# A change to a kernel

A Trainium2 kernel in Tile for eight cores. Each change is traced through the code before it is run; then its result is given, and at the end why.

## The inputs

From the reference program:

~~~python
kernel_name = 'mk_cond_seq_d2_seqx_r2_f1f0e5'
~~~

The reference program's inputs, by name, type and shape, before any split over the cores:

~~~text
x: bfloat16 [4, 1024, 576]
cond_1152: bfloat16 [4, 576]
L0_cond_W_qkv: bfloat16 [576, 1728]
L0_cond_b_qkv: bfloat16 [1728]
L0_cond_W_proj: bfloat16 [576, 576]
L0_cond_b_proj: bfloat16 [576]
L0_cond_W_fc1: bfloat16 [576, 2304]
L0_cond_b_fc1: bfloat16 [2304]
L0_cond_W_fc2: bfloat16 [2304, 576]
L0_cond_b_fc2: bfloat16 [576]
L0_cond_W_ada: bfloat16 [576, 3456]
L0_cond_b_ada: bfloat16 [3456]
L1_cond_P: bfloat16 [576, 64]
L1_cond_W: bfloat16 [2016, 576]
L1_cond_b: bfloat16 [2016]
~~~

## The kernel

This version passes the check below.

~~~python
import numpy as np
import concourse.bass as bass
import concourse.tile as tile
from concourse import mybir
from concourse.kernels.custom_comms.operand import DstId, remote_transfer
from concourse.libnrt import (
    TRN2_NUM_CORES_PER_NODE as NODE,
    PhysicalAddress,
    get_dma_mask_from_physical,
    logical_to_physical_core_id,
)
BF = mybir.dt.bfloat16
F32 = mybir.dt.float32
I32 = mybir.dt.int32
ACT = mybir.ActivationFunctionType
ALU = mybir.AluOpType
AX = mybir.AxisListType
C = 576
H = 16
D = 36
FF = 2304
T = 512
NT = 4
KT = 5
GROUPS = [list(range(8))]
KS = [(k * 128, min(128, C - k * 128)) for k in range(KT)]
def partner_table(node_id_4):
    phys_of = [logical_to_physical_core_id(lg, node_id_4, trn_type="TRN2") for lg in range(NODE)]
    t = {}
    for lg, ps in enumerate(phys_of):
        r = lg % 8
        pd = phys_of[lg - r + (r ^ 1)]
        t[ps] = (pd, get_dma_mask_from_physical(ps, pd))
    return t
PARTNER = [partner_table(0), partner_table(1)]
ALIKE = PARTNER[0] == PARTNER[1]
def partner_of(arm):
    return PARTNER[arm.node_id_4 & 1][arm.pa.phys]
def input_shard_spec():
    return {"x": (("core_a", "core_b"), "hbm", None)}
def kernel(tc, ins, outs):
    nc = tc.nc
    out = outs[0]
    x = ins["x"]
    cond = ins["cond_1152"]
    Wqkv, bqkv = ins["L0_cond_W_qkv"], ins["L0_cond_b_qkv"]
    Wproj, bproj = ins["L0_cond_W_proj"], ins["L0_cond_b_proj"]
    Wfc1, bfc1 = ins["L0_cond_W_fc1"], ins["L0_cond_b_fc1"]
    Wfc2, bfc2 = ins["L0_cond_W_fc2"], ins["L0_cond_b_fc2"]
    Wada, bada = ins["L0_cond_W_ada"], ins["L0_cond_b_ada"]
    P_in, W1, b1 = ins["L1_cond_P"], ins["L1_cond_W"], ins["L1_cond_b"]
    n = 64
    eye = np.eye(128, dtype=np.float32)
    su = np.triu(np.ones((n, n), np.float32), 1)
    consts = np.zeros((128, 128 + 64 * 2), np.float32)
    consts[:, :128] = eye
    consts[:n, 128:192] = su
    consts[:n, 192:256] = su.T
    ctab = nc.inline_tensor(consts, "ctab")
    ii = np.arange(n)
    idx = (ii * (n - 1) - ii * (ii - 1) // 2 - ii).astype(np.int32)[:, None]
    itab = nc.inline_tensor(idx, "itab")
    import contextlib
    es = contextlib.ExitStack()
    with es:
        cst = es.enter_context(tc.sbuf_pool(name="cst", bufs=1))
        wrk = es.enter_context(tc.sbuf_pool(name="wrk", bufs=2))
        psS = es.enter_context(tc.psum_pool(name="psS", bufs=2))
        psO = es.enter_context(tc.psum_pool(name="psO", bufs=2))
        psM = es.enter_context(tc.psum_pool(name="psM", bufs=2))
        def mm(o, l, r, start, stop, **kw):
            nc.tensor.matmul(o, l, r, start=start, stop=stop, **kw)
        pid = nc.sync.partition_id()
        ada = cst.tile([64, 8, 7], F32, name="ada")
        Araw = cst.tile([126, 8, 2], F32, name="Araw")
        QK = cst.tile([128, 2, 8, T], BF, name="QK", tag="big")
        KP = cst.tile([128, 8, T], BF, name="KP")
        QT, KO = QK[:, 0], QK[:, 1]
        VP = cst.tile([128, NT, H, 37], BF, name="VP")
        es_cc = es.enter_context(contextlib.ExitStack())
        cc = es_cc.enter_context(tc.collective(replica_groups=GROUPS, shared_outs=[ada[:], Araw[:], KP[:], VP[:]], sems=8))
        next_sem = iter(cc.sems)
        zeros = {}
        def zt(name, groups):
            t_ = cst.tile([128, groups, 64], F32, name=name)
            nc.gpsimd.memset(t_[:], 0.0)
            return t_
        warm = cst.tile([1, 1], F32, name="warm")
        nc.vector.memset(warm[:], 0.0)
        apid = nc.scalar.partition_id()
        c_sb = cst.tile([4, C], BF, name="c_sb")
        nc.sync.dma_start(out=c_sb[:], in_=cond[:, :])
        x_sb = cst.tile([128, NT, C], BF, name="x_sb")
        xr = x[:, :, :].flatten().rearrange("(t p c) -> p t c", p=128, c=C)
        cf = cst.tile([128, 256], F32, name="cf")
        nc.sync.dma_start(out=cf[:], in_=ctab[:, :])
        for t in range(0, NT, 2):
            nc.sync.dma_start(out=x_sb[:, t:t + 2, :], in_=xr[:, t:t + 2, :])
        Wa = cst.tile([128, KT, 448], BF, name="Wa")
        aoff = nc.s_assert_within(apid * 448 - (apid // 7) * 128, 0, 3008,
                                  skip_runtime_bounds_check_because="the index is in 0..7, so the start is 448 * index or, for index 7, 3008")
        nc.scalar.dma_start(out=Wa[:, 0:4, :], in_=Wada[0:512, bass.ds(aoff, 448)].rearrange("(k p) c -> p k c", p=128))
        nc.scalar.dma_start(out=Wa[0:64, 4, :], in_=Wada[512:576, bass.ds(aoff, 448)])
        nc.scalar.dma_start(out=Wa[64:65, 4, :], in_=bada[:].rearrange("(o c) -> o c", o=1)[:, bass.ds(aoff, 448)])
        P_sb = cst.tile([128, KT, 64], BF, name="P_sb")
        nc.sync.dma_start(out=P_sb[:, 0:4, :], in_=P_in[0:512, :].rearrange("(k p) c -> p k c", p=128))
        nc.sync.dma_start(out=P_sb[0:64, 4, :], in_=P_in[512:576, :])
        def load_w(name, W, b, cols, eng):
            w = cst.tile([128, KT, cols], BF, name=name, tag=name)
            eng.dma_start(out=w[:, 0:4, :], in_=W[0:512, :].rearrange("(k p) c -> p k c", p=128))
            eng.dma_start(out=w[0:64, 4, :], in_=W[512:576, :])
            eng.dma_start(out=w[64:65, 4, :], in_=b[:].rearrange("(o c) -> o c", o=1))
            return w
        Wq = load_w("Wq", Wqkv, bqkv, 3 * C, nc.sync)
        Wv = cst.tile([126, 2, C], BF, name="Wv")
        nc.sync.dma_start(out=Wv[:], in_=W1[bass.ds(pid * 252, 252), :].rearrange("(m p) c -> p m c", p=126))
        WvT = cst.tile([128, KT, 252], BF, name="WvT")
        nc.sync.dma_start(out=WvT[64:65, 4, :], in_=b1[:].rearrange("(o c) -> o c", o=1)[:, bass.ds(pid * 252, 252)])
        idx_sb = cst.tile([64, 1], I32, name="idx_sb")
        nc.sync.dma_start(out=idx_sb[:], in_=itab[:, :])
        Wp = load_w("Wp", Wproj, bproj, C, nc.sync)
        W1s = load_w("W1s", Wfc1, bfc1, FF, nc.sync)
        W2s = cst.tile([128, 18, C], BF, name="W2s")
        nc.sync.dma_start(out=W2s[:], in_=Wfc2[:, :].rearrange("(k p) c -> p k c", p=128))
        b2b = cst.tile([128, C], BF, name="b2b")
        nc.sync.dma_start(out=b2b[:], in_=bfc2[:].partition_broadcast(128))
        idb = cst.tile([128, 128], BF, name="idb")
        nc.vector.tensor_copy(idb[:], cf[:, 0:128])
        idf = cf[0:64, 0:64]
        MU = cf[0:64, 128:192]
        ML = cf[0:64, 192:256]
        nc.scalar.activation(warm[:], warm[:], ACT.Exp)
        psT = psM.tile([128, KT, 4], BF, name="psT", tag="M")
        for k, (k0, kn) in enumerate(KS):
            nc.tensor.transpose(psT[0:kn, k, :], c_sb[:, k0:k0 + kn], idb[0:4, 0:4])
        cT = cst.tile([128, KT, 4], F32, name="cT")
        eT = cst.tile([128, KT, 4], F32, name="eT")
        nc.vector.memset(cT[:, 4, :], 0.0)
        nc.vector.tensor_copy(cT[:, 0:4, :], psT[:, 0:4, :])
        nc.vector.tensor_copy(cT[0:64, 4, :], psT[0:64, 4, :])
        nc.scalar.activation(eT[:], cT[:], ACT.Exp, scale=-1.0)
        nc.vector.tensor_scalar(eT[:], eT[:], 1.0, None, op0=ALU.add)
        nc.vector.reciprocal(eT[:], eT[:])
        sT = cst.tile([128, KT, 4, 2], BF, name="sT")
        for d in range(2):
            nc.vector.tensor_tensor(sT[:, :, :, d], eT[:], cT[:], op=ALU.mult)
        nc.vector.memset(sT[64:65, 4, :, :], 1.0)
        psA = psM.tile([64, 7, 8], F32, name="psA", tag="M")
        for m in range(7):
            for k in range(KT):
                kn = 128 if k < 4 else 65
                mm(psA[:, m, :], Wa[0:kn, k, m * 64:(m + 1) * 64], sT[0:kn, k].rearrange("p a b -> p (a b)"), k == 0, k == KT - 1)
        ada_src = cst.tile([64, 8, 7], F32, name="ada_src")
        nc.vector.tensor_copy(ada_src[:].rearrange("p s m -> p m s"), psA[:])
        rv = next(next_sem)
        inc = cc.remote_dma_broadcast_einops(ada[:], ada_src[:], remote_sem=rv, rearrange="R p S m -> S p R m")
        cc.wait_inc(rv, inc, acquire=[ada[:]])
        adaf = ada[:].rearrange("p r m -> p (r m)")
        mod = cst.tile([128, 6, KT], F32, name="mod")
        for s in range(6):
            for par in range(2):
                nb = 5 - par
                b0 = 9 * s + par
                dst = mod[64 * par:64 * par + 64, s, 0:nb]
                cols = [b if b < 49 else b + 2 for b in range(b0, b0 + 2 * nb, 2)]
                runs = []
                for i, cidx in enumerate(cols):
                    if runs and cidx == runs[-1][1][-1] + 2:
                        runs[-1][1].append(cidx)
                    else:
                        runs.append((i, [cidx]))
                for i0, rr in runs:
                    addc = 1.0 if s in (1, 4) else 0.0
                    nc.vector.tensor_scalar(mod[64 * par:64 * par + 64, s, i0:i0 + len(rr)],
                                            adaf[:, rr[0]:rr[-1] + 1:2], addc, None, op0=ALU.add)
        mhalf = cst.tile([128, 4], F32, name="mhalf")
        nc.gpsimd.memset(mhalf[:], -0.5)
        def norm(srcs, dsts):
            m = len(srcs)
            mv = wrk.tile([128, 4, 2], F32, name="mv")
            for i, src in enumerate(srcs):
                st = wrk.tile([128, 2, 6], F32, name="st", bufs=4)
                for q in range(2):
                    nc.vector.bn_stats(st[:, q, :], src[:, q * 288:(q + 1) * 288])
                nc.vector.bn_aggr(mv[:, i, :], st[:])
            rs = wrk.tile([128, 4], F32, name="rs")
            ve = wrk.tile([128, 4], F32, name="ve")
            nc.vector.tensor_scalar(ve[:, 0:m], mv[:, 0:m, 1], 1e-6, None, op0=ALU.add)
            nc.gpsimd.tensor_tensor(rs[:, 0:m], ve[:, 0:m], mhalf[:, 0:m], op=ALU.pow)
            for i, (src, dst) in enumerate(zip(srcs, dsts)):
                nc.vector.tensor_scalar(dst, src, mv[:, i, 0:1], rs[:, i:i + 1], op0=ALU.subtract, op1=ALU.mult)
        def to_feat(src, dst, sec, tiles, k, use_act):
            k0, kn = KS[k]
            lo, n = tiles[0] * 128, len(tiles) * 128
            ps = psM.tile([128, n], BF, name="psF", tag="M")
            for i, t in enumerate(tiles):
                nc.tensor.transpose(ps[0:kn, i * 128:(i + 1) * 128], src[:, t, k0:k0 + kn], idb[:])
            d = dst[0:kn, k, lo:lo + n]
            if sec is None:
                if use_act:
                    nc.scalar.copy(d, ps[0:kn, :])
                else:
                    nc.vector.tensor_copy(d, ps[0:kn, :])
            elif use_act:
                nc.scalar.activation(d, ps[0:kn, :], ACT.Identity, bias=mod[0:kn, sec, k:k + 1], scale=mod[0:kn, sec + 1, k:k + 1])
            else:
                nc.vector.tensor_scalar(d, ps[0:kn, :], mod[0:kn, sec + 1, k:k + 1], mod[0:kn, sec, k:k + 1], op0=ALU.mult, op1=ALU.add)
        xn = cst.tile([128, NT, C], BF, name="xn", tag="xn")
        for hf in range(2):
            ts = (2 * hf, 2 * hf + 1)
            norm([x_sb[:, t, :] for t in ts], [xn[:, t, :] for t in ts])
        kp = [128, 128, 128, 128, 65]
        sh = {}
        def small(rows=64, cols=64, name="sm", bufs=3):
            return wrk.tile([rows, cols], F32, name=name, bufs=bufs)
        def zt2(name, groups):
            return [zt(name + str(i), groups) for i in range(2)]
        G = zt("G", 2)
        Wcs = zt2("Wc", 3)
        t1 = zt("t1", 1)
        Fl, Fu, Yt = zt("Fl", 2), zt("Fu", 1), zt("Yt", 2)
        P1t = zt("P1t", 2)
        Lts, Ubs = zt2("Lt", 2), zt2("Ub", 2)
        An, Exs, X2s = zt("An", 2), zt2("Ex", 1), zt2("X2", 3)
        def sq(pool_tag, name, groups=1):
            return psM.tile([128, groups, 64], F32, name=name, tag="M")
        def qr_gen():
            psg = psM.tile([64, 64], F32, name="psg", tag="M")
            for k, (k0, kn) in enumerate(KS):
                mm(psg[:], P_sb[0:kn, k, :], P_sb[0:kn, k, :], k == 0, k == KT - 1)
            nc.vector.tensor_copy(G[0:64, 0, :], psg[:])
            dscr = small(name="dscr")
            dia = cst.tile([64, 1], F32, name="dia")
            nc.vector.tensor_tensor(dscr[:], G[0:64, 0, :], idf, op=ALU.mult)
            nc.vector.reduce_sum(dia[:], dscr[:], axis=AX.X)
            nc.vector.tensor_scalar(dia[:], dia[:], 1e-30, None, op0=ALU.max)
            nc.gpsimd.tensor_tensor(dia[:], dia[:], mhalf[0:64, 0:1], op=ALU.pow)
            cur = 0
            for j in range(2):
                nc.vector.tensor_scalar(Wcs[0][0:64, j, :], idf, dia[:, 0:1], None, op0=ALU.mult)
            MLh = cst.tile([64, 64], F32, name="MLh")
            MUh = cst.tile([64, 64], F32, name="MUh")
            idh = cst.tile([64, 64], F32, name="idh")
            nc.vector.tensor_scalar(idh[:], idf, 0.5, None, op0=ALU.mult)
            nc.vector.tensor_tensor(MLh[:], ML, idh[:], op=ALU.add)
            nc.vector.tensor_tensor(MUh[:], MU, idh[:], op=ALU.add)
            yield
            for it in range(5):
                Wc = Wcs[cur]
                ps1 = sq("M", "ps1")
                mm(ps1[:], G[:], Wc[:, 1, :], True, True)
                nc.vector.tensor_copy(t1[0:64, 0, :], ps1[0:64, 0, :])
                yield
                ps2 = sq("M", "ps2")
                mm(ps2[:], Wc[:, 1:3, :], t1[:, 0, :], True, True)
                E = small(name="E")
                nc.vector.tensor_tensor(E[:], ps2[0:64, 0, :], idf, op=ALU.subtract)
                nc.vector.tensor_tensor(Fl[0:64, 0, :], E[:], MLh[:], op=ALU.mult)
                nc.vector.tensor_tensor(Fu[0:64, 0, :], E[:], MUh[:], op=ALU.mult)
                Yp = small(name="Yp")
                nc.vector.tensor_tensor(Yp[:], idf, Fu[0:64, 0, :], op=ALU.subtract)
                yield
                ps3 = sq("M", "ps3")
                mm(ps3[:], Fl[:], Fu[:, 0, :], True, True)
                nc.vector.tensor_tensor(Yt[0:64, 0, :], Yp[:], ps3[0:64, 0, :], op=ALU.add)
                yield
                ps4 = sq("M", "ps4", 2)
                mm(ps4[:, 0, :], Yt[:], Wc[:, 0, :], True, True)
                mm(ps4[:, 1, :], Wc[:, 0:2, :], Yt[:, 0, :], True, True)
                cur ^= 1
                nc.vector.tensor_copy(Wcs[cur][0:64, 0:2, :], ps4[0:64])
                yield
            Wc = Wcs[cur]
            sh["newton"] = True
            P1f = cst.tile([64, 64], F32, name="P1f")
            nc.vector.tensor_copy(P1f[:], P_sb[0:64, 0, :])
            pst = psM.tile([64, 64], F32, name="pst", tag="M")
            nc.tensor.transpose(pst[:], P1f[:], idf)
            nc.vector.tensor_copy(P1t[0:64, 0, :], pst[:])
            yield
            psq = sq("M", "psq", 2)
            mm(psq[:, 0, :], P1t[:], Wc[:, 1, :], True, True)
            mm(psq[:, 1, :], Wc[:, 1:3, :], P1t[:, 0, :], True, True)
            Qq = cst.tile([64, 2, 64], F32, name="Qq")
            nc.vector.tensor_copy(Qq[:], psq[0:64])
            yield
            rec_u = None
            NSW = 10
            for it in range(NSW):
                Lt, Ub = Lts[it % 2], Ubs[it % 2]
                Ln_, Un = Lts[(it + 1) % 2], Ubs[(it + 1) % 2]
                if it == 0:
                    Rz = Qq
                else:
                    Rz = wrk.tile([64, 2, 64], F32, name="Rz")
                    psc = sq("M", "psc", 2)
                    mm(psc[:, 0, :], Lt[:], Ub[:, 0, :], True, True)
                    mm(psc[:, 1, :], Ub[:], Lt[:, 0, :], True, True)
                    nc.vector.tensor_tensor(Rz[:], Qq[:], psc[0:64], op=ALU.subtract)
                yield
                ds = small(name="ds")
                dq = wrk.tile([64, 1], F32, name="dq")
                nc.vector.tensor_tensor(ds[:], Rz[:, 0, :], idf, op=ALU.mult)
                nc.vector.reduce_sum(dq[:], ds[:], axis=AX.X)
                sg = wrk.tile([64, 1], F32, name="sg", bufs=4)
                nc.vector.tensor_scalar(sg[:], dq[:], 0.0, 0.5, op0=ALU.is_ge, op1=ALU.subtract)
                ud = wrk.tile([64, 1], F32, name="ud", bufs=4)
                nc.vector.tensor_scalar(ud[:], sg[:], 2.0, dq[:, 0:1], op0=ALU.mult, op1=ALU.add)
                if it < NSW - 1:
                    tu = small(name="tu")
                    nc.vector.tensor_tensor(tu[:], Rz[:, 0, :], MU, op=ALU.mult)
                    nc.vector.scalar_tensor_tensor(Un[0:64, 0, :], idf, ud[:, 0:1], tu[:], op0=ALU.mult, op1=ALU.add)
                    rec_n = wrk.tile([64, 1], F32, name="rec_u", bufs=3)
                    nc.vector.reciprocal(rec_n[:], ud[:])
                    if rec_u is None:
                        rec_u = rec_n
                    tl = small(name="tl")
                    nc.vector.tensor_tensor(tl[:], Rz[:, 1, :], MU, op=ALU.mult)
                    if it == 0:
                        nc.vector.tensor_scalar(Ln_[0:64, 0, :], tl[:], rec_u[:, 0:1], None, op0=ALU.mult)
                    else:
                        nc.vector.scalar_tensor_tensor(Ln_[0:64, 0, :], tl[:], rec_u[:, 0:1], Lt[0:64, 0, :], op0=ALU.mult, op1=ALU.add)
                    rec_u = rec_n
                    yield
            sgn = cst.tile([64, 1], F32, name="sgn")
            nc.vector.tensor_scalar(sgn[:], sg[:], -2.0, None, op0=ALU.mult)
            Ws = cst.tile([64, 64], F32, name="Ws")
            nc.vector.tensor_scalar(Ws[:], Wc[0:64, 0, :], sgn[:, 0:1], None, op0=ALU.mult)
            psw = psM.tile([64, 64], F32, name="psw", tag="M")
            nc.tensor.transpose(psw[:], Ws[:], idf)
            WsT = cst.tile([64, 64], BF, name="WsT")
            nc.vector.tensor_copy(WsT[:], psw[:])
            yield
            PT = cst.tile([64, C], BF, name="PT")
            ps = psM.tile([64, C], BF, name="psP", tag="M")
            for k, (k0, kn) in enumerate(KS):
                nc.tensor.transpose(ps[:, k0:k0 + kn], P_sb[0:kn, k, :], idb[0:kn, 0:kn])
            nc.vector.tensor_copy(PT[:], ps[:])
            yield
            U = cst.tile([128, KT, 64], BF, name="U")
            ps = psM.tile([128, KT, 64], F32, name="psU", tag="M")
            for k, (k0, kn) in enumerate(KS):
                mm(ps[0:kn, k, :], PT[:, k0:k0 + kn], WsT[:], True, True)
            nc.vector.tensor_copy(U[:, 0:4, :], ps[:, 0:4, :])
            nc.vector.tensor_copy(U[0:64, 4, :], ps[0:64, 4, :])
            sh["U"] = U
            yield
            UT = cst.tile([64, C], BF, name="UT")
            for h in range(2):
                ps = psM.tile([64, 288], F32, name="psUT", tag="M")
                mm(ps[:], WsT[:], PT[:, 288 * h:288 * h + 288], True, True)
                nc.vector.tensor_copy(UT[:, 288 * h:288 * h + 288], ps[:])
                yield
            sh["UT"] = UT
            yield
        def rot_gen():
            for k, (k0, kn) in enumerate(KS):
                ps = psM.tile([128, 252], BF, name="psW", tag="M")
                for m in range(2):
                    nc.tensor.transpose(ps[0:kn, m * 126:m * 126 + 126], Wv[:, m, k0:k0 + kn], idb[0:126, 0:126])
                nc.vector.tensor_copy(WvT[0:kn, k], ps[0:kn])
                yield
            psv = psM.tile([126, 2, 8], F32, name="psv", tag="M")
            for m in range(2):
                for k in range(KT):
                    mm(psv[:, m, :], WvT[0:kp[k], k, m * 126:m * 126 + 126], sT[0:kp[k], k].rearrange("p a b -> p (a b)"), k == 0, k == KT - 1)
            v_src = cst.tile([126, 8, 2], F32, name="v_src")
            nc.vector.tensor_copy(v_src[:].rearrange("p s m -> p m s"), psv[:])
            inc = cc.remote_dma_broadcast_einops(Araw[:], v_src[:], remote_sem=sem_v, rearrange="R p S m -> S p R m")
            cc.wait_inc(sem_v, inc, acquire=[Araw[:]])
            yield
            yield
            yield
            psvt = psM.tile([16, 126], F32, name="psvt", tag="M")
            nc.tensor.transpose(psvt[:], Araw[:].rearrange("p r m -> p (r m)"), cf[0:126, 0:126])
            vt = cst.tile([16, 126], F32, name="vt")
            nc.vector.tensor_copy(vt[:], psvt[:])
            vd = nc.dram_tensor("vd", [2016], F32)
            nc.sync.dma_start(out=vd[:].rearrange("(a b) -> a b", b=126), in_=vt[:])
            Aup = cst.tile([64, 64], F32, name="Aup")
            nc.vector.memset(Aup[:, 0:1], 0.0)
            nc.gpsimd.indirect_dma_start(out=Aup[:, 1:64], out_offset=None, in_=vd[:].rearrange("(n o) -> n o", o=1),
                                         in_offset=bass.IndirectOffsetOnAxis(ap=idx_sb[:, 0:1], axis=0))
            nc.vector.tensor_tensor(Aup[:], Aup[:], MU, op=ALU.mult)
            for _ in range(6):
                yield
            psa = psM.tile([64, 64], F32, name="psa", tag="M")
            nc.tensor.transpose(psa[:], Aup[:], idf)
            SQ = 6
            DEG = 8
            Ad = small(name="Ad")
            nc.vector.tensor_tensor(Ad[:], psa[:], Aup[:], op=ALU.subtract)
            nc.vector.tensor_scalar(An[0:64, 0, :], Ad[:], 2.0 ** -SQ, None, op0=ALU.mult)
            nc.vector.scalar_tensor_tensor(Exs[0][0:64, 0, :], An[0:64, 0, :], -1.0 / DEG, idf, op0=ALU.mult, op1=ALU.add)
            cur = 0
            yield
            for d in range(DEG - 1, 0, -1):
                ps = sq("M", "pse")
                mm(ps[:], An[:], Exs[cur][:, 0, :], True, True)
                cur ^= 1
                nc.vector.scalar_tensor_tensor(Exs[cur][0:64, 0, :], ps[0:64, 0, :], 1.0 / d, idf, op0=ALU.mult, op1=ALU.add)
                yield
            E = Exs[cur]
            ps = psM.tile([64, 64], F32, name="pset", tag="M")
            nc.tensor.transpose(ps[:], E[0:64, 0, :], idf)
            nc.vector.tensor_copy(X2s[0][0:64, 0, :], E[0:64, 0, :])
            nc.vector.tensor_copy(X2s[0][0:64, 1, :], ps[:])
            yield
            for s in range(SQ):
                X2, Xn = X2s[s % 2], X2s[(s + 1) % 2]
                ps = sq("M", "psx", 2)
                mm(ps[:, 0, :], X2[:, 1:3, :], X2[:, 0, :], True, True)
                mm(ps[:, 1, :], X2[:, 0:2, :], X2[:, 1, :], True, True)
                nc.vector.tensor_copy(Xn[0:64, 0:2, :], ps[0:64])
                yield
            X2 = X2s[SQ % 2]
            while "UT" not in sh:
                yield
            RmT = cst.tile([64, 64], BF, name="RmT")
            nc.vector.tensor_tensor(RmT[:], X2[0:64, 1, :], idf, op=ALU.subtract)
            Mr = cst.tile([64, C], BF, name="Mr")
            for h in range(2):
                ps = psM.tile([64, 288], F32, name="psMr", tag="M")
                mm(ps[:], RmT[:], sh["UT"][:, 288 * h:288 * h + 288], True, True)
                nc.vector.tensor_copy(Mr[:, 288 * h:288 * h + 288], ps[:])
                yield
            sh["Mr"] = Mr
        def gate_gen():
            gb = cst.tile([128, 2, C], BF, name="gb")
            ones = cst.tile([128, 128], BF, name="ones")
            nc.vector.memset(ones[:], 1.0)
            for gi, sec in enumerate((2, 5)):
                for k, (k0, kn) in enumerate(KS):
                    dg = wrk.tile([128, 128], BF, name="dg")
                    nc.vector.tensor_scalar(dg[0:kn, 0:kn], idb[0:kn, 0:kn], mod[0:kn, sec, k:k + 1], None, op0=ALU.mult)
                    ps = psM.tile([128, 128], F32, name="psG", tag="M")
                    mm(ps[:, 0:kn], ones[0:kn, :], dg[0:kn, 0:kn], True, True)
                    nc.vector.tensor_copy(gb[:, gi, k0:k0 + kn], ps[:, 0:kn])
                    yield
            for k in range(KT):
                nc.gpsimd.tensor_tensor(Wp[0:kp[k], k, :], Wp[0:kp[k], k, :], gb[0:kp[k], 0, :], op=ALU.mult)
            for k in range(18):
                nc.gpsimd.tensor_tensor(W2s[:, k, :], W2s[:, k, :], gb[:, 1, :], op=ALU.mult)
                yield
            nc.gpsimd.tensor_tensor(b2b[:], b2b[:], gb[:, 1, :], op=ALU.mult)
            yield
        hT = cst.tile([128, KT, T], BF, name="hT", tag="hT")
        VO = cst.tile([128, NT, H, 37], BF, name="VO")
        O_sb = cst.tile([128, NT, C], BF, name="O_sb")
        OT = cst.tile([128, KT, T], BF, name="OT")
        x1b = cst.tile([128, NT, C], F32, name="x1b")
        xn2 = xn
        nc.gpsimd.memset(VO[:, :, :, 36:37], 1.0)
        nc.gpsimd.memset(hT[64:65, 4, :], 1.0)
        nc.gpsimd.memset(OT[64:65, 4, :], 1.0)
        sem_v = next(next_sem)
        g_qr, g_rot, g_gate = qr_gen(), rot_gen(), gate_gen()
        while "newton" not in sh:
            next(g_qr)
        for k in range(KT):
            to_feat(xn, hT, 0, range(NT), k, k % 2 == 1)
        def qk(p, which):
            dst, base = ((QT, 0), (KO, C))[which]
            ps = psM.tile([128, T], F32, name="psQ", tag="M")
            for k in range(KT):
                for h in range(2):
                    c0 = base + (2 * p + h) * D
                    mm(ps[64 * h:64 * h + 64, :], Wq[0:kp[k], k, c0:c0 + 64], hT[0:kp[k], k, :], k == 0, k == KT - 1)
            nc.vector.tensor_copy(dst[:, p, :], ps[:])
        def vproj(t):
            for h in range(2):
                ps = psM.tile([128, 288], F32, name="psV", tag="M")
                for k in range(KT):
                    mm(ps[:], hT[0:kp[k], k, t * 128:(t + 1) * 128], Wq[0:kp[k], k, 2 * C + 288 * h:2 * C + 288 * h + 288],
                       k == 0, k == KT - 1)
                nc.vector.tensor_copy(VO[:, t, 8 * h:8 * h + 8, 0:36], ps[:].rearrange("p (a d) -> p a d", d=D))
        def exchange(pairs):
            rv = next(next_sem)
            for arm in tc.SwitchCoreId([mybir.EngineType.Pool], n=NODE if ALIKE else 4 * NODE):
                dst, mask = partner_of(arm)
                pa = PhysicalAddress.from_phys(dst)
                engines = [e for e in range(16) if mask >> e & 1]
                share = len(engines) // len(pairs)
                sends = []
                for n_, (d, s) in enumerate(pairs):
                    m = sum(1 << e for e in engines[n_ * share:(n_ + 1) * share])
                    sends.append(remote_transfer(dst_ids=[DstId(rid=pa.rid, pnc=pa.pnc)], dma_engine_mask=m,
                                                 remote_sem=rv.sem, src=s, dst=d))
                cc.remote_dma_fused(sends)
            cc.wait_inc(rv, share * len(pairs), acquire=[d for d, _ in pairs])
        oacc = {}
        def unit(p, hf, own, kt2):
            if (p, hf) not in oacc:
                oacc[p, hf] = psO.tile([128, 2, 2, 37], F32, name="psOa", tag="O")
            oa = oacc[p, hf]
            Ks, Vs = (KO, VO) if own else (KP, VP)
            S = psS.tile([128, 2, 2, 256], F32, name="psS", tag="S")
            for j in range(2):
                kt = 2 * kt2 + j
                for h in range(2):
                    mm(S[:, h, j, :], Ks[64 * h:64 * h + D, p, kt * 128:(kt + 1) * 128], QT[64 * h:64 * h + D, p, hf * 256:hf * 256 + 256],
                       j == 0, True, skip_group_check=True)
            Pt = wrk.tile([128, 2, 2, 256], BF, name="Pt", bufs=4)
            nc.scalar.activation(Pt[:], S[:], ACT.Exp, scale=float(D) ** -0.5)
            for j in range(2):
                for h in range(2):
                    for q in range(2):
                        first = own and kt2 == 0 and j == 0 and h == 0 and q == 0
                        last = (not own) and kt2 == 1 and j == 1 and h == 1 and q == 1
                        mm(oa[:, q, h, :], Pt[:, h, j, q * 128:(q + 1) * 128], Vs[:, 2 * kt2 + j, 2 * p + h, :], first, last, skip_group_check=True)
            if not own and kt2 == 1:
                rec = wrk.tile([128, 2, 2, 1], F32, name="rec")
                nc.vector.reciprocal(rec[:], oa[:, :, :, 36:37])
                nc.vector.tensor_tensor(O_sb[:, 2 * hf:2 * hf + 2, 72 * p:72 * p + 72].rearrange("p q (h d) -> p q h d", h=2), oa[:, :, :, 0:36],
                                        rec[:].broadcast_to([128, 2, 2, 36]), op=ALU.mult)
        def post(hf, act):
            ts = (2 * hf, 2 * hf + 1)
            for k in range(KT):
                to_feat(O_sb, OT, None, ts, k, act and k % 2 == 1)
                yield
            x1s = []
            for t in ts:
                x1 = wrk.tile([128, C], F32, name="x1", bufs=3)
                for h in range(2):
                    ps = psM.tile([128, 288], F32, name="psPr", tag="M")
                    for k in range(KT):
                        mm(ps[:], OT[0:kp[k], k, t * 128:(t + 1) * 128], Wp[0:kp[k], k, 288 * h:288 * h + 288], k == 0, k == KT - 1)
                    nc.vector.tensor_tensor(x1[:, 288 * h:288 * h + 288], ps[:], x_sb[:, t, 288 * h:288 * h + 288], op=ALU.add)
                    yield
                x1s.append(x1)
            norm([x1[:] for x1 in x1s], [xn2[:, t, :] for t in ts])
            for t, x1 in zip(ts, x1s):
                nc.gpsimd.tensor_tensor(x1b[:, t, :], x1[:], b2b[:], op=ALU.add)
            yield
            for k in range(KT):
                to_feat(xn2, h2T, 3, ts, k, act and k % 2 == 1)
                yield
        def step(g, n=1):
            for _ in range(n):
                next(g, None)
        def drain(g):
            for _ in g:
                pass
        def vo_flat(v):
            return v[:].rearrange("p t h d -> p (t h d)")
        def kx(a, b):
            return KP[:, a:b, :].rearrange("p a t -> p (a t)"), KO[:, a:b, :].rearrange("p a t -> p (a t)")
        qk(0, 0)
        qk(0, 1)
        for kt2 in range(2):
            vproj(2 * kt2)
            vproj(2 * kt2 + 1)
            unit(0, 0, True, kt2)
        exchange([kx(0, 1), (vo_flat(VP), vo_flat(VO))])
        qk(1, 0)
        qk(1, 1)
        exchange([kx(1, 2)])
        todo = [(p, w) for p in range(2, 8) for w in range(2)]
        units = []
        units += [(1, 0, True, 0), (1, 0, True, 1)]
        units += [(0, 0, False, 0), (0, 0, False, 1), (1, 0, False, 0), (1, 0, False, 1)]
        for p in range(2, 8):
            units += [(p, 0, o, j) for o in (True, False) for j in range(2)]
        done = 2
        for i, u in enumerate(units):
            unit(*u)
            if todo and u[0] < 8:
                p, w = todo.pop(0)
                qk(p, w)
                if w == 1 and p in (3, 5, 7):
                    exchange([kx(p - 1, p + 1)])
            else:
                step(g_qr)
            step(g_rot)
            step(g_gate)
        h2T = cst.tile([128, KT, T], BF, name="h2T", tag="hT")
        nc.gpsimd.memset(h2T[64:65, 4, :], 1.0)
        g_post = post(0, False)
        n = 0
        for p in range(8):
            for o in (True, False):
                for j in range(2):
                    unit(p, 1, o, j)
                    step(g_qr)
                    step(g_rot)
                    step(g_gate)
                    n += 1
                    if n > 3:
                        step(g_post)
        for g in (g_qr, g_rot, g_gate, g_post):
            drain(g)
        es_cc.close()
        U, Mr = sh["U"], sh["Mr"]
        gT = cst.tile([128, 18, T], BF, name="gT", tag="big")
        evs = [cst.tile([128, 2, 8, C], BF, name="ev0", tag="Wq"), cst.tile([128, 2, 8, C], BF, name="ev1", tag="W1s")]
        cc = es.enter_context(tc.collective(replica_groups=GROUPS, shared_outs=[e[:] for e in evs], sems=4))
        next_sem = iter(cc.sems)
        def fc1(hf, g):
            for m0 in range(0, 18, 4):
                nm = min(4, 18 - m0)
                ps = psS.tile([128, 4, 256], F32, name="psF1", tag="S")
                for j in range(nm):
                    m = m0 + j
                    for k in range(KT):
                        mm(ps[:, j, :], W1s[0:kp[k], k, m * 128:(m + 1) * 128], h2T[0:kp[k], k, hf * 256:hf * 256 + 256], k == 0 and j % 2 == 0, k == KT - 1,
                           skip_group_check=True)
                    step(g)
                nc.scalar.activation(gT[:, m0:m0 + nm, hf * 256:hf * 256 + 256], ps[:, 0:nm, :], ACT.Gelu_apprx_tanh)
        def fc2(t):
            ps = psS.tile([128, 2, 512], F32, name="psF2", tag="S")
            for h in range(2):
                for k in range(18):
                    mm(ps[:, h, 0:288], gT[:, k, t * 128:(t + 1) * 128], W2s[:, k, 288 * h:288 * h + 288], k == 0, k == 17)
            return ps
        def finish(t, ps):
            x2 = wrk.tile([128, C], F32, name="x2")
            nc.vector.tensor_tensor(x2[:].rearrange("p (h c) -> p h c", h=2), ps[:, :, 0:288],
                                    x1b[:, t, :].rearrange("p (h c) -> p h c", h=2), op=ALU.add)
            x2h = wrk.tile([128, C], BF, name="x2h")
            nc.vector.tensor_copy(x2h[:], x2[:])
            yield
            pst2 = psM.tile([128, KT, 128], BF, name="pst2", tag="M")
            for k, (k0, kn) in enumerate(KS):
                nc.tensor.transpose(pst2[0:kn, k, :], x2h[:, k0:k0 + kn], idb[:])
            x2T = wrk.tile([128, KT, 128], BF, name="x2T")
            nc.vector.tensor_copy(x2T[:, 0:4, :], pst2[:, 0:4, :])
            nc.scalar.copy(x2T[0:64, 4, :], pst2[0:64, 4, :])
            yield
            psz = psO.tile([64, 128], F32, name="psz", tag="O")
            for k, (k0, kn) in enumerate(KS):
                mm(psz[:], U[0:kn, k, :], x2T[0:kn, k, :], k == 0, k == KT - 1)
            zT = wrk.tile([64, 128], BF, name="zT")
            nc.vector.tensor_copy(zT[:], psz[:])
            yield
            psr = [psM.tile([128, 288], F32, name="psR", tag="M") for _ in range(2)]
            for h in range(2):
                mm(psr[h][:], zT[:], Mr[:, 288 * h:288 * h + 288], True, True)
            fin = wrk.tile([128, C], BF, name="fin")
            for h in range(2):
                nc.vector.tensor_tensor(fin[:, 288 * h:288 * h + 288], psr[h][:], x2[:, 288 * h:288 * h + 288], op=ALU.add)
            every = evs[t // 2][:, t % 2]
            rv = next(next_sem)
            inc = cc.remote_dma_broadcast_einops(every, fin[:], remote_sem=rv, repeat="R p c -> S p R c")
            cc.wait_inc(rv, inc, acquire=[every])
            ov = out[:, :, :].flatten().rearrange("(r t p c) -> t p r c", r=8, t=NT, p=128)
            nc.sync.dma_start(out=ov[t], in_=every)
        g1 = post(1, True)
        fc1(0, g1)
        drain(g1)
        a0 = fc2(0)
        a1 = fc2(1)
        f0 = finish(0, a0)
        f1 = finish(1, a1)
        def both():
            for g in (f0, f1):
                for _ in g:
                    yield
                yield
        gb_ = both()
        fc1(1, gb_)
        drain(gb_)
        a2 = fc2(2)
        f2 = finish(2, a2)
        a3 = fc2(3)
        drain(f2)
        drain(finish(3, a3))
~~~

## The check

Each version is built for the chip and then run in the instruction-level simulator with its race detector on. The run must end, and the outputs must be finite and agree with the reference within bounds. A version can fail by a data race, a semaphore race, a deadlock, NaN or inf, wrong values, a read of memory that it has not written, or a refusal by the build. The simulator fills memory that was never written with NaN and refuses most reads of bytes that still belong to an earlier tile. Tile gives a tile its slot at its first write; tiles of one tag take their slots in the order in which the code first writes them, while other ready work may be reordered; a deadlock over slots is found when the kernel is built.

## Change 1, to the kernel above

~~~diff
--- before.py
+++ after.py
@@ -66,7 +66,8 @@
         cst = es.enter_context(tc.sbuf_pool(name="cst", bufs=1))
         wrk = es.enter_context(tc.sbuf_pool(name="wrk", bufs=2))
         psS = es.enter_context(tc.psum_pool(name="psS", bufs=2))
-        psO = es.enter_context(tc.psum_pool(name="psO", bufs=2))
+        psO = es.enter_context(tc.psum_pool(name="psO", bufs=1))
+        psC = es.enter_context(tc.psum_pool(name="psC", bufs=1))
         psM = es.enter_context(tc.psum_pool(name="psM", bufs=2))
         def mm(o, l, r, start, stop, **kw):
             nc.tensor.matmul(o, l, r, start=start, stop=stop, **kw)
@@ -94,36 +95,52 @@
         xr = x[:, :, :].flatten().rearrange("(t p c) -> p t c", p=128, c=C)
         cf = cst.tile([128, 256], F32, name="cf")
         nc.sync.dma_start(out=cf[:], in_=ctab[:, :])
-        for t in range(0, NT, 2):
-            nc.sync.dma_start(out=x_sb[:, t:t + 2, :], in_=xr[:, t:t + 2, :])
         Wa = cst.tile([128, KT, 448], BF, name="Wa")
         aoff = nc.s_assert_within(apid * 448 - (apid // 7) * 128, 0, 3008,
                                   skip_runtime_bounds_check_because="the index is in 0..7, so the start is 448 * index or, for index 7, 3008")
         nc.scalar.dma_start(out=Wa[:, 0:4, :], in_=Wada[0:512, bass.ds(aoff, 448)].rearrange("(k p) c -> p k c", p=128))
         nc.scalar.dma_start(out=Wa[0:64, 4, :], in_=Wada[512:576, bass.ds(aoff, 448)])
         nc.scalar.dma_start(out=Wa[64:65, 4, :], in_=bada[:].rearrange("(o c) -> o c", o=1)[:, bass.ds(aoff, 448)])
+        for t in range(0, NT):
+            nc.sync.dma_start(out=x_sb[:, t, :], in_=xr[:, t, :])
+        def load_w(name, W, b, cols, eng, step=4):
+            w = cst.tile([128, KT, cols], BF, name=name, tag=name)
+            load_into(w, W, b, eng, step)
+            return w
+        def load_into(w, W, b, eng, step):
+            for k in range(0, 4, step):
+                eng.dma_start(out=w[:, k:k + step, :], in_=W[128 * k:128 * (k + step), :].rearrange("(k p) c -> p k c", p=128))
+            eng.dma_start(out=w[0:64, 4, :], in_=W[512:576, :])
+            eng.dma_start(out=w[64:65, 4, :], in_=b[:].rearrange("(o c) -> o c", o=1))
+        Wq = load_w("Wq", Wqkv, bqkv, 3 * C, nc.sync, 1)
         P_sb = cst.tile([128, KT, 64], BF, name="P_sb")
         nc.sync.dma_start(out=P_sb[:, 0:4, :], in_=P_in[0:512, :].rearrange("(k p) c -> p k c", p=128))
         nc.sync.dma_start(out=P_sb[0:64, 4, :], in_=P_in[512:576, :])
-        def load_w(name, W, b, cols, eng):
-            w = cst.tile([128, KT, cols], BF, name=name, tag=name)
-            eng.dma_start(out=w[:, 0:4, :], in_=W[0:512, :].rearrange("(k p) c -> p k c", p=128))
-            eng.dma_start(out=w[0:64, 4, :], in_=W[512:576, :])
-            eng.dma_start(out=w[64:65, 4, :], in_=b[:].rearrange("(o c) -> o c", o=1))
-            return w
-        Wq = load_w("Wq", Wqkv, bqkv, 3 * C, nc.sync)
         Wv = cst.tile([126, 2, C], BF, name="Wv")
         nc.sync.dma_start(out=Wv[:], in_=W1[bass.ds(pid * 252, 252), :].rearrange("(m p) c -> p m c", p=126))
         WvT = cst.tile([128, KT, 252], BF, name="WvT")
         nc.sync.dma_start(out=WvT[64:65, 4, :], in_=b1[:].rearrange("(o c) -> o c", o=1)[:, bass.ds(pid * 252, 252)])
         idx_sb = cst.tile([64, 1], I32, name="idx_sb")
         nc.sync.dma_start(out=idx_sb[:], in_=itab[:, :])
-        Wp = load_w("Wp", Wproj, bproj, C, nc.sync)
-        W1s = load_w("W1s", Wfc1, bfc1, FF, nc.sync)
+        Wp = cst.tile([128, KT, C], BF, name="Wp")
+        W1s = cst.tile([128, KT, FF], BF, name="W1s", tag="W1s")
         W2s = cst.tile([128, 18, C], BF, name="W2s")
-        nc.sync.dma_start(out=W2s[:], in_=Wfc2[:, :].rearrange("(k p) c -> p k c", p=128))
         b2b = cst.tile([128, C], BF, name="b2b")
-        nc.sync.dma_start(out=b2b[:], in_=bfc2[:].partition_broadcast(128))
+        def load_late(src):
+            nc.vector.tensor_copy(Wp[0:D, :, 0:1], src.broadcast_to([D, KT, 1]))
+            load_into(Wp, Wproj, bproj, nc.sync, 4)
+        def load_late1(src, lo, hi):
+            nc.vector.tensor_copy(W1s[0:D, lo:hi, 0:1], src.broadcast_to([D, hi - lo, 1]))
+            for k in range(lo, min(hi, 4)):
+                nc.sync.dma_start(out=W1s[:, k, :], in_=Wfc1[128 * k:128 * (k + 1), :])
+            if hi == 5:
+                nc.sync.dma_start(out=W1s[0:64, 4, :], in_=Wfc1[512:576, :])
+                nc.sync.dma_start(out=W1s[64:65, 4, :], in_=bfc1[:].rearrange("(o c) -> o c", o=1))
+        def load_late2(src, lo, hi):
+            nc.vector.tensor_copy(W2s[0:D, lo:hi, 0:1], src.broadcast_to([D, hi - lo, 1]))
+            nc.sync.dma_start(out=W2s[:, lo:hi, :], in_=Wfc2[128 * lo:128 * hi, :].rearrange("(k p) c -> p k c", p=128))
+            if lo == 0:
+                nc.sync.dma_start(out=b2b[:], in_=bfc2[:].partition_broadcast(128))
         idb = cst.tile([128, 128], BF, name="idb")
         nc.vector.tensor_copy(idb[:], cf[:, 0:128])
         idf = cf[0:64, 0:64]
@@ -145,13 +162,15 @@
         for d in range(2):
             nc.vector.tensor_tensor(sT[:, :, :, d], eT[:], cT[:], op=ALU.mult)
         nc.vector.memset(sT[64:65, 4, :, :], 1.0)
-        psA = psM.tile([64, 7, 8], F32, name="psA", tag="M")
-        for m in range(7):
+        psA = psM.tile([128, 4, 8], F32, name="psA", tag="M")
+        for m in range(4):
+            w = min(128, 448 - 128 * m)
             for k in range(KT):
                 kn = 128 if k < 4 else 65
-                mm(psA[:, m, :], Wa[0:kn, k, m * 64:(m + 1) * 64], sT[0:kn, k].rearrange("p a b -> p (a b)"), k == 0, k == KT - 1)
+                mm(psA[0:w, m, :], Wa[0:kn, k, m * 128:m * 128 + w], sT[0:kn, k].rearrange("p a b -> p (a b)"), k == 0, k == KT - 1)
         ada_src = cst.tile([64, 8, 7], F32, name="ada_src")
-        nc.vector.tensor_copy(ada_src[:].rearrange("p s m -> p m s"), psA[:])
+        for par in range(2):
+            nc.vector.tensor_copy(ada_src[:, :, par:7:2].rearrange("p s m -> p m s"), psA[64 * par:64 * par + 64, 0:4 - par, :])
         rv = next(next_sem)
         inc = cc.remote_dma_broadcast_einops(ada[:], ada_src[:], remote_sem=rv, rearrange="R p S m -> S p R m")
         cc.wait_inc(rv, inc, acquire=[ada[:]])
@@ -223,9 +242,9 @@
         Lts, Ubs = zt2("Lt", 2), zt2("Ub", 2)
         An, Exs, X2s = zt("An", 2), zt2("Ex", 1), zt2("X2", 3)
         def sq(pool_tag, name, groups=1):
-            return psM.tile([128, groups, 64], F32, name=name, tag="M")
+            return psC.tile([128, groups, 64], F32, name=name, tag="C")
         def qr_gen():
-            psg = psM.tile([64, 64], F32, name="psg", tag="M")
+            psg = psC.tile([64, 64], F32, name="psg", tag="C")
             for k, (k0, kn) in enumerate(KS):
                 mm(psg[:], P_sb[0:kn, k, :], P_sb[0:kn, k, :], k == 0, k == KT - 1)
             nc.vector.tensor_copy(G[0:64, 0, :], psg[:])
@@ -274,7 +293,7 @@
             sh["newton"] = True
             P1f = cst.tile([64, 64], F32, name="P1f")
             nc.vector.tensor_copy(P1f[:], P_sb[0:64, 0, :])
-            pst = psM.tile([64, 64], F32, name="pst", tag="M")
+            pst = psC.tile([64, 64], F32, name="pst", tag="C")
             nc.tensor.transpose(pst[:], P1f[:], idf)
             nc.vector.tensor_copy(P1t[0:64, 0, :], pst[:])
             yield
@@ -326,19 +345,19 @@
             nc.vector.tensor_scalar(sgn[:], sg[:], -2.0, None, op0=ALU.mult)
             Ws = cst.tile([64, 64], F32, name="Ws")
             nc.vector.tensor_scalar(Ws[:], Wc[0:64, 0, :], sgn[:, 0:1], None, op0=ALU.mult)
-            psw = psM.tile([64, 64], F32, name="psw", tag="M")
+            psw = psC.tile([64, 64], F32, name="psw", tag="C")
             nc.tensor.transpose(psw[:], Ws[:], idf)
             WsT = cst.tile([64, 64], BF, name="WsT")
             nc.vector.tensor_copy(WsT[:], psw[:])
             yield
             PT = cst.tile([64, C], BF, name="PT")
-            ps = psM.tile([64, C], BF, name="psP", tag="M")
+            ps = psC.tile([64, C], BF, name="psP", tag="C")
             for k, (k0, kn) in enumerate(KS):
                 nc.tensor.transpose(ps[:, k0:k0 + kn], P_sb[0:kn, k, :], idb[0:kn, 0:kn])
             nc.vector.tensor_copy(PT[:], ps[:])
             yield
             U = cst.tile([128, KT, 64], BF, name="U")
-            ps = psM.tile([128, KT, 64], F32, name="psU", tag="M")
+            ps = psC.tile([128, KT, 64], F32, name="psU", tag="C")
             for k, (k0, kn) in enumerate(KS):
                 mm(ps[0:kn, k, :], PT[:, k0:k0 + kn], WsT[:], True, True)
             nc.vector.tensor_copy(U[:, 0:4, :], ps[:, 0:4, :])
@@ -347,7 +366,7 @@
             yield
             UT = cst.tile([64, C], BF, name="UT")
             for h in range(2):
-                ps = psM.tile([64, 288], F32, name="psUT", tag="M")
+                ps = psC.tile([64, 288], F32, name="psUT", tag="C")
                 mm(ps[:], WsT[:], PT[:, 288 * h:288 * h + 288], True, True)
                 nc.vector.tensor_copy(UT[:, 288 * h:288 * h + 288], ps[:])
                 yield
@@ -355,12 +374,12 @@
             yield
         def rot_gen():
             for k, (k0, kn) in enumerate(KS):
-                ps = psM.tile([128, 252], BF, name="psW", tag="M")
+                ps = psC.tile([128, 252], BF, name="psW", tag="C")
                 for m in range(2):
                     nc.tensor.transpose(ps[0:kn, m * 126:m * 126 + 126], Wv[:, m, k0:k0 + kn], idb[0:126, 0:126])
                 nc.vector.tensor_copy(WvT[0:kn, k], ps[0:kn])
                 yield
-            psv = psM.tile([126, 2, 8], F32, name="psv", tag="M")
+            psv = psC.tile([126, 2, 8], F32, name="psv", tag="C")
             for m in range(2):
                 for k in range(KT):
                     mm(psv[:, m, :], WvT[0:kp[k], k, m * 126:m * 126 + 126], sT[0:kp[k], k].rearrange("p a b -> p (a b)"), k == 0, k == KT - 1)
@@ -371,7 +390,7 @@
             yield
             yield
             yield
-            psvt = psM.tile([16, 126], F32, name="psvt", tag="M")
+            psvt = psC.tile([16, 126], F32, name="psvt", tag="C")
             nc.tensor.transpose(psvt[:], Araw[:].rearrange("p r m -> p (r m)"), cf[0:126, 0:126])
             vt = cst.tile([16, 126], F32, name="vt")
             nc.vector.tensor_copy(vt[:], psvt[:])
@@ -384,7 +403,7 @@
             nc.vector.tensor_tensor(Aup[:], Aup[:], MU, op=ALU.mult)
             for _ in range(6):
                 yield
-            psa = psM.tile([64, 64], F32, name="psa", tag="M")
+            psa = psC.tile([64, 64], F32, name="psa", tag="C")
             nc.tensor.transpose(psa[:], Aup[:], idf)
             SQ = 6
             DEG = 8
@@ -401,7 +420,7 @@
                 nc.vector.scalar_tensor_tensor(Exs[cur][0:64, 0, :], ps[0:64, 0, :], 1.0 / d, idf, op0=ALU.mult, op1=ALU.add)
                 yield
             E = Exs[cur]
-            ps = psM.tile([64, 64], F32, name="pset", tag="M")
+            ps = psC.tile([64, 64], F32, name="pset", tag="C")
             nc.tensor.transpose(ps[:], E[0:64, 0, :], idf)
             nc.vector.tensor_copy(X2s[0][0:64, 0, :], E[0:64, 0, :])
             nc.vector.tensor_copy(X2s[0][0:64, 1, :], ps[:])
@@ -420,7 +439,7 @@
             nc.vector.tensor_tensor(RmT[:], X2[0:64, 1, :], idf, op=ALU.subtract)
             Mr = cst.tile([64, C], BF, name="Mr")
             for h in range(2):
-                ps = psM.tile([64, 288], F32, name="psMr", tag="M")
+                ps = psC.tile([64, 288], F32, name="psMr", tag="C")
                 mm(ps[:], RmT[:], sh["UT"][:, 288 * h:288 * h + 288], True, True)
                 nc.vector.tensor_copy(Mr[:, 288 * h:288 * h + 288], ps[:])
                 yield
@@ -455,18 +474,21 @@
         nc.gpsimd.memset(OT[64:65, 4, :], 1.0)
         sem_v = next(next_sem)
         g_qr, g_rot, g_gate = qr_gen(), rot_gen(), gate_gen()
-        while "newton" not in sh:
-            next(g_qr)
         for k in range(KT):
             to_feat(xn, hT, 0, range(NT), k, k % 2 == 1)
-        def qk(p, which):
-            dst, base = ((QT, 0), (KO, C))[which]
+        def qk(m):
             ps = psM.tile([128, T], F32, name="psQ", tag="M")
             for k in range(KT):
-                for h in range(2):
-                    c0 = base + (2 * p + h) * D
-                    mm(ps[64 * h:64 * h + 64, :], Wq[0:kp[k], k, c0:c0 + 64], hT[0:kp[k], k, :], k == 0, k == KT - 1)
-            nc.vector.tensor_copy(dst[:, p, :], ps[:])
+                mm(ps[:], Wq[0:kp[k], k, 128 * m:128 * m + 128], hT[0:kp[k], k, :], k == 0, k == KT - 1)
+            st = wrk.tile([128, T], BF, name="qst", bufs=3)
+            nc.vector.tensor_copy(st[:], ps[:])
+            f = 128 * m
+            while f < 128 * m + 128:
+                which, h = f // C, (f % C) // D
+                e = min(which * C + (h + 1) * D, 128 * m + 128)
+                row = 64 * (h % 2) + (f % C) - h * D
+                nc.sync.dma_start(out=QK[row:row + e - f, which, h // 2, :], in_=st[f - 128 * m:e - 128 * m, :])
+                f = e
         def vproj(t):
             for h in range(2):
                 ps = psM.tile([128, 288], F32, name="psV", tag="M")
@@ -544,35 +566,32 @@
         def vo_flat(v):
             return v[:].rearrange("p t h d -> p (t h d)")
         def kx(a, b):
-            return KP[:, a:b, :].rearrange("p a t -> p (a t)"), KO[:, a:b, :].rearrange("p a t -> p (a t)")
-        qk(0, 0)
-        qk(0, 1)
-        for kt2 in range(2):
-            vproj(2 * kt2)
-            vproj(2 * kt2 + 1)
-            unit(0, 0, True, kt2)
-        exchange([kx(0, 1), (vo_flat(VP), vo_flat(VO))])
-        qk(1, 0)
-        qk(1, 1)
-        exchange([kx(1, 2)])
-        todo = [(p, w) for p in range(2, 8) for w in range(2)]
-        units = []
-        units += [(1, 0, True, 0), (1, 0, True, 1)]
+            return [(KP[r:r + D, a:b, :].rearrange("p a t -> p (a t)"), KO[r:r + D, a:b, :].rearrange("p a t -> p (a t)")) for r in (0, 64)]
+        for m in (0, 4, 5, 1):
+            qk(m)
+        for t in range(4):
+            vproj(t)
+        exchange(kx(0, 2) + [(vo_flat(VP), vo_flat(VO))])
+        events = {1: [(qk, 6)], 2: [(qk, 2)], 3: [(exchange, kx(2, 4))], 5: [(qk, 7)], 7: [(qk, 3)], 8: [(exchange, kx(4, 6))],
+                  9: [(qk, 8)], 11: [(exchange, kx(6, 8))]}
+        events.setdefault(4, []).append((load_late, KP[0:D, 1:2, 0:1]))
+        events.setdefault(6, []).append((load_late1, KP[0:D, 1:2, 0:1], 0, 5))
+        events.setdefault(10, []).append((load_late2, KP[0:D, 3:4, 0:1], 0, 6))
+        events.setdefault(15, []).append((load_late2, KP[0:D, 5:6, 0:1], 6, 12))
+        events.setdefault(20, []).append((load_late2, KP[0:D, 7:8, 0:1], 12, 18))
+        units = [(0, 0, True, 0), (0, 0, True, 1), (1, 0, True, 0), (1, 0, True, 1)]
         units += [(0, 0, False, 0), (0, 0, False, 1), (1, 0, False, 0), (1, 0, False, 1)]
-        for p in range(2, 8):
+        units = [(0, 0, True, 0), (0, 0, True, 1), (0, 0, False, 0), (0, 0, False, 1)]
+        for p in range(1, 8):
             units += [(p, 0, o, j) for o in (True, False) for j in range(2)]
-        done = 2
         for i, u in enumerate(units):
             unit(*u)
-            if todo and u[0] < 8:
-                p, w = todo.pop(0)
-                qk(p, w)
-                if w == 1 and p in (3, 5, 7):
-                    exchange([kx(p - 1, p + 1)])
-            else:
-                step(g_qr)
+            for f_, *a_ in events.get(i, []):
+                f_(*a_)
+            step(g_qr)
             step(g_rot)
-            step(g_gate)
+            if i > 8:
+                step(g_gate)
         h2T = cst.tile([128, KT, T], BF, name="h2T", tag="hT")
         nc.gpsimd.memset(h2T[64:65, 4, :], 1.0)
         g_post = post(0, False)
~~~

### Trace

1. The diff in order.
   - Pools: `psO` goes to `bufs=1`, and a new `psC` has `bufs=1`.
   - Loads: x goes tile by tile. `Wq` moves ahead of `P_sb` and loads in 128-row pieces. `Wp`, `W1s`, `W2s` and `b2b` are filled by `load_late`, `load_late1` and `load_late2`.
   - `psA` becomes [128, 4, 8] and is evacuated in two strided halves.
   - The PSUM tiles of `qr_gen` and `rot_gen` move to tag C.
   - The Newton pre-run goes away. `qk(m)` projects 128 columns, stages them in `qst` and spreads them by DMA into `QK`.
   - `kx` sends rows 0–35 and 64–99. The schedule uses `events`, `g_qr` steps on every unit, and `g_gate` starts at i = 9.

2. PSUM space. `psS` tiles [128, 2, 2, 256] F32 take 4096 B, two banks, so two buffers take 4 banks. `psO` 1, `psC` 1 and `psM` 2 make 8 of 8.

3. Can one `psO` slot deadlock? It could if two accumulators were open together. The first `units` list does open (1,0) before (0,0) finishes, but `units = [(0, 0, True, 0), ...` replaces it. Units 0–3 are p=0, 4–7 are p=1, and 28–31 are p=7. Each p ends with the reciprocal and multiply that read `oa` before the next p writes. The hf=1 loop has the same form, and `psz` is read by `zT` within its own step. No second tile is needed while the first is open.

4. Can one `psC` slot deadlock between two interleaved generators? A tile live across a `yield` could do it. `psg`, `ps1` to `ps4`, `pst`, `psq`, `psc`, `psw`, `psP`, `psU` and `psUT` are each read before the next `yield`. So are `psW`, `psv`, `psvt`, `psa`, `pse`, `pset`, `psx` and `psMr`. `psa` is consumed by `Ad`, `psx` by the copy to `Xn`. `psvt` waits for `Araw` before its first write, and its remote producer needs no later C tile. The slot always comes back.

5. Ada blocks. With m=0..3, w = 128, 128, 128, 64. Block b = 2m + par lies at rows 64·par. For par 0, `ada_src[:, :, 0:7:2]` has 4 columns against `psA[0:64, 0:4]`. For par 1, columns 1, 3, 5 match `psA[64:128, 0:3]`. The unwritten upper half of m=3 is not read. The groups run one after another, so a later start flag clearing the bank's bits, as the Trainium skill's PSUM page describes, harms no open sum. Input at partition 64 with output at 0 is one PSUM input, in whole quadrants.

6. The spreading in `qk`. For m=0, f=0 gives h=0, e=36, row 0; f=108 gives h=3, e=128, row 64, 20 rows. For m=4, f=512 gives h=14, e=540, row 8, 28 rows; f=540 gives h=15, row 64; f=576 gives which=1, h=0. For m=8, f=1024 has f%C=448, h=12, row 16, e=1044; the last piece ends at 1152. Every head gets its 36 rows at 64·(h%2), exactly what `unit` reads; rows 36–63 are neither sent nor read.

7. Is each chunk projected before use?
   - Before the units, m = 0, 4, 5, 1 covers Q for p=0..2 (columns to 255) and K for p=0,1 (576–719).
   - K of p=2,3 is 720–863, in m=5 and 6; qk(6) is event 1, the exchange event 3, first use i=8.
   - p=3 needs Q to 287, m=2, event 2, used at i=12.
   - K of p=4,5 (864–1007) needs m=6,7: event 5, then exchange at 8, use at 16.
   - Q of p=5 needs m=3, event 7.
   - K of p=6,7 (1008–1151) needs m=7,8: event 9, exchange 11, use at 24. Q of p=7 (504–575) uses m=3 and 4.

   Nothing is read early.

8. Exchange counts. Before, one or two pairs; now three at first, then two. `share = len(engines) // len(pairs)`: if the mask has 16 engines, 5 each and a wait of 15; with two pairs 8 each and 16. The masks are disjoint slices and the wait uses the same `share`. Could 36 rows over 5 or 8 engines change the increments? `remote_transfer`'s body and the mask's value are not printed, so this remains open; the expression treats each masked engine as one increment. Semaphores used: ada, sem_v and 4 exchanges, 6 of 8.

9. Late loads. `Wp[0:D, :, 0:1]` takes `KP[0:D, 1:2, 0:1]` broadcast to [36, 5, 1], received by the first exchange; the load then overwrites it, ordered by overlap. KP index 3 comes from the event 3 exchange (used at 10), index 5 from event 8 (15), index 7 from event 11 (20). Can the sync queue cycle? Event 4's load waits for the peer's first exchange, whose QK DMAs precede it on both cores; each later gate likewise waits only on an exchange traced earlier. No cycle forms.

10. Gating order. Gate steps 1–10 run at i=9..18; step 11 at i=19 scales `Wp` (loaded at 4) and W2s 0. W2s k runs at i=19+k: k=6 at 25 after event 15, k=12 at 31 after event 20. In the second half k=13..17 fall on units 0–4 and `b2b` on unit 5. `post` starts on unit 3, with five transposes and four projections, so its `x1b` add comes on unit 12, after `b2b` is scaled. W1s (event 6) precedes fc1.

11. Generators. `g_qr` yields about 48 times against 64 units, and `g_rot` waits on "UT"; the final drain takes `g_qr` first, so that wait ends. `U` and `Mr` exist afterward.

12. SBUF. Growth is `qst`, 3 × 1024 B. A sum of constants is near 169,400 B and of work tiles near 34,900 B; with `qst` about 207,400 B against about 208 KiB, a little over 5 KiB of room.

13. Forecast. No certain fault appears. The riskiest new access is the 36-row, three-way exchange into `KP`; `cc.wait_inc(rv, share * len(pairs), acquire=...)` closes it with counts built from the same `share`. What remains is the unseen helper's treatment of uneven engine splits. A pass is expected.

Verdict before the run: it passes the check (chance of passing: 78 in 100).

### Result

The version passed the check.

## Why change 1 passed

A near version read memory that it had not written, or went out of bounds:

~~~text
concourse.bass_interp.WorkerFailure: Worker process crashed during simulation: 1 (exit code 1), 2 (exit code 1), 3 (exit code 1), 4 (exit code 1), 5 (exit code 1), 6 (exit code 1), 7 (exit code 1), 8 (exit code 1)
Worker 1 raised RuntimeError: Attempt to read data for sbuf tensor QK_116 (id: 8) accessed memory that's partially uninitialized
(The other workers' errors are in this exception's `raised`, and on stderr.)
~~~

From that version to this one:

~~~diff
--- before.py
+++ after.py
@@ -128,8 +128,8 @@
         b2b = cst.tile([128, C], BF, name="b2b")
         def load_late(src):
-            nc.vector.tensor_copy(Wp[:, :, 0:1], src.broadcast_to([128, KT, 1]))
+            nc.vector.tensor_copy(Wp[0:D, :, 0:1], src.broadcast_to([D, KT, 1]))
             load_into(Wp, Wproj, bproj, nc.sync, 4)
         def load_late1(src, lo, hi):
-            nc.vector.tensor_copy(W1s[:, lo:hi, 0:1], src.broadcast_to([128, hi - lo, 1]))
+            nc.vector.tensor_copy(W1s[0:D, lo:hi, 0:1], src.broadcast_to([D, hi - lo, 1]))
             for k in range(lo, min(hi, 4)):
                 nc.sync.dma_start(out=W1s[:, k, :], in_=Wfc1[128 * k:128 * (k + 1), :])
@@ -138,5 +138,5 @@
                 nc.sync.dma_start(out=W1s[64:65, 4, :], in_=bfc1[:].rearrange("(o c) -> o c", o=1))
         def load_late2(src, lo, hi):
-            nc.vector.tensor_copy(W2s[:, lo:hi, 0:1], src.broadcast_to([128, hi - lo, 1]))
+            nc.vector.tensor_copy(W2s[0:D, lo:hi, 0:1], src.broadcast_to([D, hi - lo, 1]))
             nc.sync.dma_start(out=W2s[:, lo:hi, :], in_=Wfc2[128 * lo:128 * hi, :].rearrange("(k p) c -> p k c", p=128))
             if lo == 0:
@@ -567,17 +567,17 @@
             return v[:].rearrange("p t h d -> p (t h d)")
         def kx(a, b):
-            return KP[:, a:b, :].rearrange("p a t -> p (a t)"), KO[:, a:b, :].rearrange("p a t -> p (a t)")
+            return [(KP[r:r + D, a:b, :].rearrange("p a t -> p (a t)"), KO[r:r + D, a:b, :].rearrange("p a t -> p (a t)")) for r in (0, 64)]
         for m in (0, 4, 5, 1):
             qk(m)
         for t in range(4):
             vproj(t)
-        exchange([kx(0, 2), (vo_flat(VP), vo_flat(VO))])
-        events = {1: [(qk, 6)], 2: [(qk, 2)], 3: [(exchange, [kx(2, 4)])], 5: [(qk, 7)], 7: [(qk, 3)], 8: [(exchange, [kx(4, 6)])],
-                  9: [(qk, 8)], 11: [(exchange, [kx(6, 8)])]}
-        events.setdefault(4, []).append((load_late, KP[:, 1:2, 0:1]))
-        events.setdefault(6, []).append((load_late1, KP[:, 1:2, 0:1], 0, 5))
-        events.setdefault(10, []).append((load_late2, KP[:, 3:4, 0:1], 0, 6))
-        events.setdefault(15, []).append((load_late2, KP[:, 5:6, 0:1], 6, 12))
-        events.setdefault(20, []).append((load_late2, KP[:, 7:8, 0:1], 12, 18))
+        exchange(kx(0, 2) + [(vo_flat(VP), vo_flat(VO))])
+        events = {1: [(qk, 6)], 2: [(qk, 2)], 3: [(exchange, kx(2, 4))], 5: [(qk, 7)], 7: [(qk, 3)], 8: [(exchange, kx(4, 6))],
+                  9: [(qk, 8)], 11: [(exchange, kx(6, 8))]}
+        events.setdefault(4, []).append((load_late, KP[0:D, 1:2, 0:1]))
+        events.setdefault(6, []).append((load_late1, KP[0:D, 1:2, 0:1], 0, 5))
+        events.setdefault(10, []).append((load_late2, KP[0:D, 3:4, 0:1], 0, 6))
+        events.setdefault(15, []).append((load_late2, KP[0:D, 5:6, 0:1], 6, 12))
+        events.setdefault(20, []).append((load_late2, KP[0:D, 7:8, 0:1], 12, 18))
         units = [(0, 0, True, 0), (0, 0, True, 1), (1, 0, True, 0), (1, 0, True, 1)]
         units += [(0, 0, False, 0), (0, 0, False, 1), (1, 0, False, 0), (1, 0, False, 1)]
~~~

`qk` now stages 128 columns and copies only real head rows: `row = 64 * (h % 2) + (f % C) - h * D`, at most 36 rows a head. So `QK` rows 36–63 and 100–127 are never written. In the starting kernel the matmul took `Wq[0:kp[k], k, c0:c0 + 64]` into 64 rows per head and `dst[:, p, :]` copied all 128, so a send of `KO[:, a:b, :]` read written bytes.

The easiest break was that send. The near version kept it: its `kx` returned `KO[:, a:b, :]` over all partitions, and the message names `QK_116`, "partially uninitialized". Here `kx` slices `r:r + D` for `r in (0, 64)`, exactly the rows `qk` fills and `unit` reads.

The narrower send leaves the same `KP` rows unfilled, so hunks 1 and 2 and the five gate lines of hunk 3 follow: the gates read `KP[0:D, ...]` and write only `[0:D]` of `Wp`, `W1s`, `W2s`. Full-height gates beside the narrowed send would have read unwritten `KP` rows; that mixture was not run.

The deciding rule comes from the check's statement and the message: every byte a send like these reads must have been written, used or not.

On a chip. No chip run of this version is shown, and a pass in the simulator leaves that open.

The trace in hindsight. The forecast was right. Step 6 decided it: it listed the 36 rows at each 64-row base and found that rows 36–63 "are neither sent nor read".

Step 12 is false: "A sum of constants is near 169,400 B". Recounted, they come to 170,008 B unpadded. With 34,708 B of work tiles (one slot set per name) and 3,072 B of `qst`, that is 207,788 B. The 32 B padding lifts it to about 208,500 B, leaving roughly 4,500 B, not "a little over 5 KiB". It still fits.

Step 8 rested on what is not printed, the mask's value and the body of `remote_transfer`. The pass settles in the simulator that the three-way and two-way counts agree with `share * len(pairs)`.

To carry over. When a full-height write into a tile is replaced by DMAs of only the useful rows, check every remaining reader of that tile, remote sends and scheduling-only copies included, for partitions that no longer receive data.
